# Two layers of cross-attention and top-two mixture-of-experts feed-forward

A Trainium2 kernel in raw Bass, and a series of changes to it. Each change is traced through the code, then its result is given.

The kernel runs two layers on one core, each a 16-head cross-attention of 1024 queries over 6404 keys followed by a mixture of eight experts. The tensor engine fills the scores for the maxima into banks 0 to 3 (`m_unit`), then per head and key tile writes scores into banks 4 to 6 and accumulates weighted values in bank 7 (`weigh`). The scalar engine turns scores into exponentials in the six-slot ring `probs` and copies bank 7 out in `evacuate`, while the vector engine reduces the maxima, normalizes and does the gating arithmetic. GpSimd writes the constant buffers once in `constants` and counts all but `ident_f` on the semaphore `rank`. Order between engines comes from semaphores alone: `mx_filled` and `mx_done` for the maxima banks, `scored`, `exp_done` and `pv_done` for scores and `probs`, and `o_raw` for bank 7.

## The inputs

The reference program's inputs, by name, type and shape:

~~~text
x: float32 [1, 1024, 128]
ctx_1024: float32 [1, 6404, 128]
mask_Bx1xSxS2_bf1: bool [1, 1, 1024, 6404]
g_xattn: float32 [2]
g_ffn: float32 [2]
L0_xattn_Wq: float32 [128, 128]
L0_xattn_bq: float32 [128]
L0_xattn_Wk: float32 [128, 128]
L0_xattn_bk: float32 [128]
L0_xattn_Wv: float32 [128, 128]
L0_xattn_bv: float32 [128]
L0_xattn_Wo: float32 [128, 128]
L0_xattn_bo: float32 [128]
L0_ffn_gamma: float32 [128]
L0_ffn_beta: float32 [128]
L0_ffn_Wg: float32 [8, 128]
L0_ffn_W1: float32 [8, 128, 512]
L0_ffn_b1: float32 [8, 512]
L0_ffn_W2: float32 [8, 512, 128]
L0_ffn_b2: float32 [8, 128]
L1_xattn_Wv: float32 [128, 128]
L1_xattn_bv: float32 [128]
L1_xattn_Wk: float32 [128, 128]
L1_xattn_bk: float32 [128]
L1_xattn_Wq: float32 [128, 128]
L1_xattn_bq: float32 [128]
L1_xattn_Wo: float32 [128, 128]
L1_xattn_bo: float32 [128]
L1_ffn_W1: float32 [8, 128, 512]
L1_ffn_b1: float32 [8, 512]
L1_ffn_W2: float32 [8, 256, 128]
L1_ffn_b2: float32 [8, 128]
L1_ffn_Wr: float32 [128, 8]
L1_ffn_br: float32 [8]
~~~

## The kernel

This version passes the check below. Parts that the changes do not touch are left out, as marked.

~~~python
from contextlib import ExitStack
import concourse.bass as bass
import numpy as np
from concourse import mybir
F32 = mybir.dt.float32
F32R = mybir.dt.float32r
BF16 = mybir.dt.bfloat16
F8 = mybir.dt.float8e5
U8 = mybir.dt.uint8
U16 = mybir.dt.uint16
I32 = mybir.dt.int32
ALU = mybir.AluOpType
ACT = mybir.ActivationFunctionType
AX = mybir.AxisListType
P = 128
C = 128
H = 16
HD = C // H
TQ = 1024
TK = 6404
QT = TQ // P
NFULL = TK // P
TAIL = TK - NFULL * P
NT = NFULL + 1
HALF = 512
E = 8
FF = 512
EPS = 1e-5
SCALE = float(HD) ** -0.5
MASKED = -1e20
PARTS = 2
KR = PARTS * PARTS * HD
ROWS_MAX = KR + 1
ROWS_EXP = KR + 3
HB = 64
KW = NT * P
KRING = 2
QRING = 3
VW = HD + 1
QG = 4
QGW = TQ // QG
KST = 3
PSLOTS = 6
EB = 3
LAG = 2
WARM = 5
KCH = -(-TK // HALF)
NPAIR = HALF // P
NU = KCH * NPAIR
AHEAD = 8
OUT_AT = 4
ROWS_AT = 47
K_GROUPS = [(0, 3), (3, 6), (6, 9), (9, KCH)]
def max_units(h):
    seq = [("max", h + 1, j) for j in range(AHEAD, NU)] if h + 1 < H else []
    seq += [("max", h + 2, j) for j in range(AHEAD)] if h + 2 < H else []
    if h:
        seq.insert(min(OUT_AT, len(seq)), ("out", h - 1, 0))
    steps = [[] for _ in range(NT)]
    for i, unit in enumerate(seq):
        steps[max(i * NT // max(len(seq), NT), OUT_AT if unit[0] == "out" else 0)].append(unit)
    return steps
FIRST_UNITS = [("max", 0, j) for j in range(NU)] + [("max", 1, j) for j in range(AHEAD)]
UNITS = FIRST_UNITS + [u for h in range(H) for step in max_units(h) for u in step] + [("out", H - 1, 0)]
UNIT_AT = {u: n for n, u in enumerate(UNITS)}
def score_units(h):
    steps = [[("score", h, 2 * t), ("score", h, 2 * t + 1)] for t in range(NT)]
    if h + 1 < H:
        steps[ROWS_AT].append(("rows", h + 1, 0))
    return steps
SCORES = [("rows", 0, 0)] + [u for h in range(H) for step in score_units(h) for u in step]
SCORE_AT = {u: n for n, u in enumerate(SCORES)}
MCH = 5
def width(t):
    return P if t < NFULL else TAIL
def block_kernel(nc, a, out):
    with ExitStack() as ctx:
        def sb(name, shape, dt=F32):
            return ctx.enter_context(nc.sbuf_tensor(name, shape, dt))
        sems = {}
        def sem(name):
            if name not in sems:
                sems[name] = ctx.enter_context(nc.semaphore(name))
            return sems[name]
        k_parts = [nc.dram_tensor(f"k_parts{l}", [C, PARTS, TK], F32, kind="Internal").ap() for l in range(2)]
        q_parts = [nc.dram_tensor(f"q_parts{l}", [C, PARTS, TQ], F32, kind="Internal").ap() for l in range(2)]
        gate_rows = [nc.dram_tensor(f"gate_rows{l}", [E, TQ], F32, kind="Internal").ap() for l in range(2)]
        ps = ctx.enter_context(nc.psum_tensor("ps", [P, 8, HALF], F32))
        def flat3(t):
            return t[:, :, :].rearrange("p a b -> p (a b)")
        ctx_t = sb("ctx_t", [P, TK])
# ... lines 92 to 95 left out
        gate_bc = k_ring[:, 0:E * TQ].bitcast(F32).rearrange("p (e q) -> p e q", e=E)
        v_all = sb("v_all", [P, NT, H, VW])
        probs = sb("probs", [P, PSLOTS, TQ])
        mask_stage = [flat3(probs)[:, n * MCH * TQ // 4:(n + 1) * MCH * TQ // 4].bitcast(U8) for n in range(2)]
        mask_junk = flat3(probs)[:, 3 * TQ:3 * TQ + MCH * TQ // 4].bitcast(BF16)
        h_ring = probs[:, 0:2, :].rearrange("p a (b c) -> p (a b) c", b=2)
        hg_ring = probs[:, 2:6, :].rearrange("p a (b c) -> p (a b) c", b=2)
        big = sb("big", [P, NT * TQ // 4])
        w1_0 = big[:, 0:E * FF].rearrange("p (e f) -> p e f", e=E)
        w2_0 = big[:, E * FF:2 * E * FF].rearrange("p (e t d) -> p e t d", e=E, t=4)
        mask_n = big[:, :].bitcast(F8).rearrange("p (t q) -> p t q", t=NT)
        spare = big[:, 2 * E * FF:]
        k_st = [of[:, 0:KST * PARTS * HALF].bitcast(F32R).rearrange("p (a b w) -> p a b w", a=KST, b=PARTS)
                for of in (flat3(probs)[:, 2 * TQ:], spare)]
        gate_t = spare[0:E, KST * PARTS * HALF:KST * PARTS * HALF + TQ]
        q_st = flat3(probs)[:, 0:2 * PARTS * HALF].bitcast(F32R).rearrange("p (a b w) -> p a b w", a=2, b=PARTS)
        x_t = spare[:, 0:TQ]
        y_t = probs[:, 1, :]
        x_n = y_t.rearrange("p (t c) -> p t c", c=C)
        x_sb = sb("x_sb", [P, QT, C])
        o_all = sb("o_all", [P, QT, C])
        x_ln = flat3(o_all).rearrange("p (t c) -> p t c", c=C)
        o_raw = sb("o_raw", [P, QGW])
        m_part = sb("m_part", [P, 2, 2, NPAIR, KCH])
        m_neg = sb("m_neg", [P, 2, NPAIR])
        m_pad = sb("m_pad", [P, NPAIR, P])
        r_den = sb("r_den", [P, QT])
        w_att = sb("w_att", [P, 2, 4, C])
        b_col = sb("b_col", [P, 2, 2])
        b_row = sb("b_row", [P, 2, 2, C])
        gb_row = sb("gb_row", [P, 2, C])
        w_gate = sb("w_gate", [P, 2, E])
        br_row = sb("br_row", [P, E])
        b1_col = sb("b1_col", [P, 2, E * 4])
        b2_sb = sb("b2_sb", [E, 2, C])
        g_raw = sb("g_raw", [P, 4])
        g_tanh = sb("g_tanh", [P, 4])
        ident_f = sb("ident_f", [P, P])
        neg_i = sb("neg_i", [P, P], BF16)
        ones_f = sb("ones_f", [P, 1])
        rank = sb("rank", [P, E])
        st = sb("st", [P, QT, 6])
        mv = sb("mv", [P, QT, 2])
        var_e = sb("var_e", [P, QT])
        std = sb("std", [P, QT])
        r_std = sb("r_std", [P, QT])
        ga_at = (KST * PARTS * HALF) + TQ
        ga = spare[:, ga_at:ga_at + 6 * QT * E].rearrange("p (n t e) -> p n t e", n=6, t=QT)
        gs = spare[:, ga_at + 6 * QT * E:ga_at + 6 * QT * E + 6 * QT].rearrange("p (n t) -> p n t", n=6)
        m_sum = sb("m_sum", [P, NFULL // MCH + 1])
        m_tot = sb("m_tot", [P, 1])
        flag_f = sb("flag_f", [1, 1])
        flag = sb("flag", [1, 1], I32)
        def mx(slot):
            return ps[:, 2 * slot:2 * slot + 2, :]
        def e_bank(unit):
            return 4 + SCORE_AT[unit] % EB
        def flat(ap):
            return ap.rearrange("p a b -> p (a b)")
        NCH = -(-TK // HALF)
        chunk_w = [min(HALF, TK - HALF * c) for c in range(NCH)]
        CTX_CHUNKS = [(0, 2 * HALF), (2 * HALF, 6 * HALF), (6 * HALF, TK)]
        ATT_IN, SMALL_IN = 8 * 16, 16 * 9
        K_IN, Q_IN = 4 * 16, 4 * 16
        RING_SET = 4 + 2 * KRING, 6 + 2 * KRING
        def attention_weights(eng, l):
            for w in "kqvo":
                eng.dma_start(w_att[:, l, "qkvo".index(w), :], a[f"w{w}{l}"]).then_inc(sem(f"att_w_in{l}"), 16)
            for n, w in enumerate("qk"):
                eng.dma_start(b_col[:, l, n:n + 1], a[f"b{w}{l}"]).then_inc(sem(f"att_w_in{l}"), 16)
            for n, w in enumerate("vo"):
                eng.dma_start(b_row[:, l, n, :], a[f"b{w}{l}"].partition_broadcast(P)).then_inc(sem(f"att_w_in{l}"), 16)
        def key_in(l, h, g):
            return sem(f"k_in_{h % KRING}_{g}"), K_IN * (l * (H // KRING) + h // KRING + 1)
        def query_in(l, h):
            return sem(f"q_in_{h % QRING}"), Q_IN * (l * len(range(h % QRING, H, QRING)) + h // QRING + 1)
        block = ctx.enter_context(nc.Block())
        @block.sync
        def _(sp):
# ... lines 175 to 188 left out
            def store_k(l):
                for c in range(NCH):
                    sp.wait_ge(sem(f"k_split{l}"), c + 1)
                    sp.dma_start(k_parts[l][:, :, HALF * c:HALF * c + chunk_w[c]],
                                 k_st[l][:, c % KST, :, 0:chunk_w[c]].bitcast(F32)).then_inc(sem(f"k_stored{l}_{c % KST}"), 16)
            def store_q(l):
                for half in range(2):
                    sp.wait_ge(sem(f"q_split{l}"), half + 1)
                    sp.dma_start(q_parts[l][:, :, HALF * half:HALF * half + HALF], q_st[:, half, :, :].bitcast(F32)).then_inc(sem(f"q_stored{l}"), 16)
# ... lines 198 to 220 left out
            def load_keys(l, h, g):
# ... lines 222 to 224 left out
                for half in range(2):
                    for part in range(PARTS):
                        row = HB * half + part * PARTS * HD
                        of = k_parts[l][h * HD:h * HD + HD, part:part + 1, k0:k1].rearrange("d o w -> o d w")
                        sp.dma_start(k_ring[row:row + PARTS * HD, off + k0:off + k1].bitcast(F32),
                                     of.broadcast_to([PARTS, HD, k1 - k0])).then_inc(key_in(l, h, g)[0], 16)
            def load_queries(l, h):
                off = h % QRING * HALF
                for half in range(2):
                    for b in range(PARTS):
                        row = HB * half + b * PARTS * HD
                        sp.dma_start(q_ring[row:row + PARTS * HD, off:off + HALF].bitcast(F32),
                                     q_parts[l][h * HD:h * HD + HD, :, HALF * half:HALF * half + HALF].rearrange("d a w -> a d w")
                                     ).then_inc(query_in(l, h)[0], 16)
            def ready(l, what):
                if what == "q":
                    sp.wait_ge(sem(f"q_stored{l}"), 16 * 2)
                else:
                    for n in range(KST):
                        sp.wait_ge(sem(f"k_stored{l}_{n}"), 16 * len(range(n, NCH, KST)))
# ... lines 245 to 260 left out
            def load_heads(l):
                for h in range(KRING, H):
                    if h >= QRING:
                        sp.wait_ge(sem(f"scored{l}"), SCORE_AT["score", h - QRING, 2 * NT - 1] + 1)
                        load_queries(l, h)
                    for g, (_, c1) in enumerate(K_GROUPS):
                        tile = min(4 * c1, NT) - 1
                        sp.wait_ge(sem(f"scored{l}"), SCORE_AT["score", h - KRING, 2 * tile + 1] + 1)
                        load_keys(l, h, g)
            def spread_gates(l):
                sp.wait_ge(sem(f"gate_t{l}"), 1)
                sp.dma_start(gate_rows[l], gate_t[:, :]).then_inc(sem(f"gate_out{l}"), 16)
                sp.wait_ge(sem(f"gate_out{l}"), 16)
                for e in range(E):
                    sp.dma_start(gate_bc[:, e, :], gate_rows[l][e:e + 1, :].rearrange("e q -> (e q)").partition_broadcast(P)
                                 ).then_inc(sem(f"gate_bc_{e}"), 16)
# ... lines 277 to 296 left out
            sp.wait_ge(sem("out_stored"), 16)
        @block.gpsimd
        def _(pool):
            chain = [0]
            def link(ins):
                chain[0] += 1
                ins.then_inc(sem("pool_chain"), 1)
                pool.wait_ge(sem("pool_chain"), chain[0])
            def set_ring(l):
                wide = E * TQ if l else KRING * KW
                if l:
                    pool.wait_ge(sem("gated0"), 2 * E * 4)
                cleared = []
                if l == 0:
                    cleared += [k_ring[row:row + 32, off + TK:off + KW] for row in (0, HB) for off in range(0, KRING * KW, KW)]
                    cleared += [q_ring[row:row + 32, :] for row in (KR, HB + KR)]
                for n, part in enumerate(cleared):
                    nc.gpsimd.memset(part.bitcast(F32), 0.0).then_inc(sem("ring_set"), 1)
                    pool.wait_ge(sem("ring_set"), n + 1)
                for n, row in enumerate((KR, HB + KR)):
                    nc.gpsimd.memset(k_ring[row:row + 32, 0:wide].bitcast(F32), 1.0).then_inc(sem("ring_set"), 1)
                    pool.wait_ge(sem("ring_set"), RING_SET[l] - 1 + n)
            def constants():
                link(nc.gpsimd.memset(ident_f[:, :], 0.0))
                nc.gpsimd.affine_select(out=ident_f[:, :], in_=ident_f[:, :], compare_op=ALU.not_equal, fill=1.0,
                                        base=0, pattern=[[-1, P]], channel_multiplier=1).then_inc(sem("ident"), 1)
                pool.wait_ge(sem("ident"), 1)
                set_ring(0)
                for e in range(E):
                    nc.gpsimd.memset(rank[:, e:e + 1], float(E - e)).then_inc(sem("rank"), 1)
                nc.gpsimd.memset(ones_f[:, :], 1.0).then_inc(sem("rank"), 1)
                nc.gpsimd.memset(m_pad[:, :, :], 0.0).then_inc(sem("rank"), 1)
                nc.gpsimd.tensor_scalar(neg_i[:, :], ident_f[:, :], MASKED, 0.0, ALU.mult, ALU.add).then_inc(sem("rank"), 1)
                pool.wait_ge(sem("rank"), E + 3)
            constants()
            set_ring(1)
        @block.scalar
        def _(act):
            A = nc.scalar.activation
            def project_k():
                for c in range(NCH):
                    w = chunk_w[c]
                    act.wait_ge(sem("k_proj0"), c + 1)
                    if c >= KST:
                        act.wait_ge(sem(f"k_stored0_{c % KST}"), 16 * (c // KST))
                    A(k_st[0][:, c % KST, 0, 0:w], ps[:, c % 2, 0:w], ACT.Identity, bias=b_col[:, 0, 1:2]).then_inc(sem("k_evac0"), 1)
            def set_v(c):
                n = min(4, NFULL - 4 * c)
                act.wait_ge(sem("v_proj0"), c + 1)
                bank = ps[:, 4 + c % 4, :].rearrange("p (t h d) -> p t h d", t=4, h=H)
                A(v_all[:, 4 * c:4 * c + n, :, 0:HD], bank[:, 0:n], ACT.Identity).then_inc(sem("v_set0"), 1)
                if c == NCH - 1:
                    act.wait_ge(sem("v_init"), 2)
                    A(v_all[0:TAIL, NFULL:NT, :, 0:HD], bank[0:TAIL, n:n + 1], ACT.Identity).then_inc(sem("v_set0"), 1)
            def std_of(tag):
                act.wait_ge(sem(f"var_{tag}"), 1)
                A(std[:, :], var_e[:, :], ACT.Sqrt).then_inc(sem(f"std_{tag}"), 1)
            def turned(tag, bank, dst):
                for half in range(2):
                    act.wait_ge(sem(f"turned_{tag}"), half + 1)
                    A(dst[:, HALF * half:HALF * half + HALF], ps[:, bank + half, :], ACT.Identity).then_inc(sem(f"copied_{tag}"), 1)
            def project_q(l):
                turned(f"q{l}", 4, x_t)
                for half in range(2):
                    act.wait_ge(sem(f"q_proj{l}"), half + 1)
                    A(q_st[:, half, 0, :], ps[:, 6 + half, :], ACT.Identity, bias=b_col[:, l, 0:1]).then_inc(sem(f"q_evac{l}"), 1)
            def sum_mask(c):
                act.wait_ge(sem(f"mask_in{c % 2}"), 16 * (c // 2 + 1))
                rows, n = (P, MCH * TQ // 2) if c < NFULL // MCH else (TAIL, TQ // 2)
                if c:
                    act.wait_ge(sem("mask_summed"), c)
                A(mask_junk[0:rows, 0:n], mask_stage[c % 2][0:rows, 0:2 * n].bitcast(U16), ACT.Copy,
                  accum_out=m_sum[0:rows, c:c + 1]).then_inc(sem("mask_summed"), 1)
            def evacuate(l, h):
                act.wait_ge(sem(f"pv_done{l}"), (h + 1) * NT)
                if h:
                    act.wait_ge(sem(f"mx_filled{l}"), UNIT_AT["out", h - 1, 0] + 1)
                A(o_raw[:, :], ps[:, 7, 0:QGW], ACT.Identity).then_inc(sem(f"o_raw{l}"), 1)
            def set_rows(l, unit):
                _, h, _ = unit
# ... lines 377 to 382 left out
            def exp_unit(l, unit):
                _, h, u = unit
                t, half = u // 2, u % 2
                k, n = width(t), h * NT + t
                if half == 0 and n >= PSLOTS:
                    act.wait_ge(sem(f"pv_done{l}"), n - PSLOTS + 1)
                act.wait_ge(sem(f"scored{l}"), SCORE_AT[unit] + 1)
                A(probs[0:k, n % PSLOTS, HALF * half:HALF * half + HALF], ps[0:k, e_bank(unit), :], ACT.Exp,
                  scale=SCALE).then_inc(sem(f"exp_done{l}"), 1)
            def exp_all(l):
# ... lines 393 to 403 left out
            def gates(l):
                act.wait_ge(sem(f"gate_in{l}"), 1)
                A(ga[:, 1, :, :], ga[:, 0, :, :], ACT.Exp).then_inc(sem(f"gate_exp{l}"), 1)
            def gates_turned(l):
                act.wait_ge(sem(f"gate_turned{l}"), 1)
                A(gate_t[:, :], flat(ps[0:E, 6:8, :]), ACT.Identity).then_inc(sem(f"gate_t{l}"), 1)
# ... lines 410 to 430 left out
            def y_out(l):
                for half in range(2):
                    act.wait_ge(sem(f"y_sum{l}"), half + 1)
                    A(y_t[:, HALF * half:HALF * half + HALF], ps[:, 4 + half, :], ACT.Identity).then_inc(sem(f"y_t{l}"), 1)
# ... lines 435 to 468 left out
        def _(dve):
            V = nc.vector
            chain = [0]
            def link(ins):
                chain[0] += 1
                ins.then_inc(sem("dve_chain"), 1)
                dve.wait_ge(sem("dve_chain"), chain[0])
            def note(ins):
                chain[0] += 1
                ins.then_inc(sem("dve_chain"), 1)
            def settle():
                dve.wait_ge(sem("dve_chain"), chain[0])
            def layer_norm(tag, src, dst, done=None):
# ... lines 482 to 490 left out
                for t in range(QT):
                    ins = V.tensor_scalar(dst[:, t, :], src[:, t, :], mv[:, t, 0:1], r_std[:, t:t + 1],
                                          ALU.subtract, ALU.mult)
                    ins.then_inc(sem(done), 1) if done else note(ins)
                settle()
            def low_half(parts, bank, bias, w):
                return V.scalar_tensor_tensor(out=parts[:, 1, 0:w], in0=bank[:, 0:w], scalar=bias,
                                              in1=parts[:, 0, 0:w].bitcast(F32), op0=ALU.add, op1=ALU.subtract)
            def split_keys():
                for c in range(NCH):
                    dve.wait_ge(sem("k_evac0"), c + 1)
                    low_half(k_st[0][:, c % KST, :, :], ps[:, c % 2, :], b_col[:, 0, 1:2], chunk_w[c]).then_inc(sem("k_split0"), 1)
            def next_keys_values():
                dve.wait_ge(sem("att_w_in1"), ATT_IN)
                for c in range(NCH):
# ... lines 506 to 514 left out
                    dve.wait_ge(sem("v_proj1"), c + 1)
                    dve.wait_ge(sem("pv_done0"), min((H - 1) * NT + 4 * c + 4, H * NT))
                    bank = ps[:, 2 + c % 2, :].rearrange("p (t h d) -> p t h d", t=4, h=H)
                    V.tensor_copy(v_all[:, 4 * c:4 * c + n, :, 0:HD], bank[:, 0:n]).then_inc(sem("v_set1"), 1)
                    if c == NCH - 1:
                        V.tensor_copy(v_all[0:TAIL, NFULL:NT, :, 0:HD], bank[0:TAIL, n:n + 1]).then_inc(sem("v_set1"), 1)
            def queries(l):
                for half in range(2):
                    dve.wait_ge(sem(f"q_evac{l}"), half + 1)
                    low_half(q_st[:, half, :, :], ps[:, 6 + half, :], b_col[:, l, 0:1], HALF).then_inc(sem(f"q_split{l}"), 1)
            def max_tile(l, n, h, j):
                c, p = j // NPAIR, j % NPAIR
                dve.wait_ge(sem(f"mx_filled{l}"), n + 1)
                V.tensor_reduce(m_part[:, h % 2, :, p, c], mx(n % 2)[:, :, 0:chunk_w[c]], AX.X, ALU.max
                                ).then_inc(sem(f"mx_done{l}"), 1)
            def whole_max(l, h):
                dve.wait_ge(sem(f"mx_done{l}"), UNIT_AT["max", h, NU - 1] + 1)
                V.tensor_reduce(m_neg[:, :, :], m_part[:, h % 2, :, :, :], AX.X, ALU.max, negate=True
                                ).then_inc(sem(f"m_whole{l}"), 1)
                dve.wait_ge(sem(f"m_whole{l}"), h + 1)
                if h:
                    dve.wait_ge(sem(f"scored{l}"), SCORE_AT["rows", h - 1, 0] + 1)
                of = m_neg[:, :, :].rearrange("p a b -> p b a")
                V.tensor_copy(m_pad[:, :, KR + 1:P:HB].bitcast(F32R), of).then_inc(sem(f"m_high{l}"), 1)
                dve.wait_ge(sem(f"m_high{l}"), h + 1)
                V.tensor_tensor(m_pad[:, :, KR + 2:P:HB], of, m_pad[:, :, KR + 1:P:HB], ALU.subtract
                                ).then_inc(sem(f"m_low{l}"), 1)
            def o_norm(l, n, h):
                o = mx(n % 2)[:, 0, 0:2 * P].rearrange("p (c g d) -> p c g d", c=2, g=QG)
                dve.wait_ge(sem(f"mx_filled{l}"), n + 1)
                V.reciprocal(r_den[:, :].rearrange("p (c g) -> p c g", c=2), o[:, :, :, HD]).then_inc(sem(f"r_den{l}"), 1)
                dve.wait_ge(sem(f"r_den{l}"), h + 1)
                V.tensor_tensor(o_all[:, :, h * HD:h * HD + HD].rearrange("p (g c) d -> p c g d", c=2), o[:, :, :, 0:HD],
                                r_den[:, :].rearrange("p (c g o) -> p c g o", c=2, o=1).broadcast_to([P, 2, QG, HD]),
                                ALU.mult).then_inc(sem(f"mx_done{l}"), 1)
            def maxima(l):
                dve.wait_ge(sem("rank"), E + 3)
                for n, (kind, h, j) in enumerate(UNITS[:-1]):
                    if kind == "out":
                        o_norm(l, n, h)
                    else:
                        max_tile(l, n, h, j)
                        if j == NU - 1:
                            whole_max(l, h)
                if l == 0:
                    next_keys_values()
                    total_mask()
                def add_bias(c0, c1):
                    V.tensor_tensor(o_all[:, :, c0:c1], o_all[:, :, c0:c1],
                                    b_row[:, l, 0:1, c0:c1].broadcast_to([P, QT, c1 - c0]), ALU.add
                                    ).then_inc(sem(f"o_biased{l}"), 1)
                dve.wait_ge(sem(f"mx_done{l}"), len(UNITS) - 1)
                add_bias(0, C - HD)
                o_norm(l, len(UNITS) - 1, H - 1)
                dve.wait_ge(sem(f"mx_done{l}"), len(UNITS))
                add_bias(C - HD, C)
            def attention_out(l):
                dve.wait_ge(sem("g_tanh"), 1)
                dve.wait_ge(sem(f"o_proj{l}"), 2)
                bias = b_row[:, l, 1:2, :].broadcast_to([P, QT, C])
                V.tensor_tensor(x_ln[:, :, :], flat(ps[:, 2:4, :]).rearrange("p (t c) -> p t c", c=C), bias, ALU.add
                                ).then_inc(sem(f"att_added{l}"), 1)
                dve.wait_ge(sem(f"att_added{l}"), 1)
                link(V.scalar_tensor_tensor(out=flat(x_sb), in0=flat(x_ln), scalar=g_tanh[:, l:l + 1], in1=flat(x_sb),
                                            op0=ALU.mult, op1=ALU.add))
            def total_mask():
                n = NFULL // MCH
                dve.wait_ge(sem("mask_summed"), n + 1)
                link(V.tensor_scalar(m_sum[:, 0:n], m_sum[:, 0:n], -257.0 * MCH * TQ / 2, None, ALU.add))
                link(V.tensor_scalar(m_sum[0:TAIL, n:n + 1], m_sum[0:TAIL, n:n + 1], -257.0 * TQ / 2, None, ALU.add))
                link(V.tensor_reduce(m_tot[:, :], m_sum[:, 0:n], AX.X, ALU.add))
                V.tensor_tensor(m_tot[0:TAIL, :], m_tot[0:TAIL, :], m_sum[0:TAIL, n:n + 1], ALU.add).then_inc(sem("mask_tot"), 1)
            def set_flag():
                dve.wait_ge(sem("mask_all"), 1)
                link(V.tensor_scalar(flag_f[:, :], ps[0:1, 7, 0:1], -0.5, None, ALU.is_lt))
                V.tensor_copy(flag[:, :], flag_f[:, :]).then_inc(sem("flag_ready"), 1)
            def top_two(l):
                logit, prob, tmp, one1, gate, one2 = (ga[:, n, :, :] for n in range(6))
                def spread(n):
                    return gs[:, n, :].rearrange("p (t o) -> p t o", o=1).broadcast_to([P, QT, E])
                rank_b = rank[:, :].rearrange("p (o e) -> p o e", o=1).broadcast_to([P, QT, E])
                raw = ps[:, 7, 0:QT * E].rearrange("p (t e) -> p t e", e=E)
                dve.wait_ge(sem(f"logits{l}"), 1)
                dve.wait_ge(sem("rank"), E + 3)
                if l:
                    link(V.tensor_tensor(tmp, raw, br_row[:, :].rearrange("p (o e) -> p o e", o=1).broadcast_to([P, QT, E]), ALU.add))
                else:
                    link(V.tensor_copy(tmp, raw))
                link(V.tensor_reduce(gs[:, 0, :], tmp, AX.X, ALU.max))
                V.tensor_tensor(logit, tmp, spread(0), ALU.subtract).then_inc(sem(f"gate_in{l}"), 1)
                dve.wait_ge(sem(f"gate_exp{l}"), 1)
                pick, low = tmp, -3e38
                if l == 0:
                    link(V.tensor_reduce(gs[:, 1, :], prob, AX.X, ALU.add))
                    link(V.reciprocal(gs[:, 2, :], gs[:, 1, :]))
                    link(V.tensor_tensor(prob, prob, spread(2), ALU.mult))
                    pick, low = prob, -4.0
                def first_best(values, one, n):
                    link(V.tensor_reduce(gs[:, n, :], values, AX.X, ALU.max))
                    link(V.tensor_tensor(one, values, spread(n), ALU.is_equal))
                    link(V.tensor_tensor(one, one, rank_b, ALU.mult))
                    link(V.tensor_reduce(gs[:, n, :], one, AX.X, ALU.max))
                    link(V.tensor_tensor(one, rank_b, spread(n), ALU.is_equal))
                def value_at(one, n):
                    link(V.tensor_tensor(gate, prob, one, ALU.mult))
                    link(V.tensor_reduce(gs[:, n, :], gate, AX.X, ALU.add))
# ... lines 621 to 660 left out
            def ffn_out(l):
# ... lines 662 to 666 left out
                V.scalar_tensor_tensor(out=flat(x_sb), in0=y, scalar=g_tanh[:, 2 + l:3 + l], in1=flat(x_sb),
                                       op0=ALU.mult, op1=ALU.add).then_inc(sem(f"ffn_done{l}" if l == 0 else "x_final"), 1)
            def turn_mask():
                dve.wait_ge(sem("flag_ready"), 1)
                with dve.If(dve.value_load(flag[0:1, 0:1], min_val=0, max_val=1) > 0):
                    V.memset(big[:, NFULL * TQ // 4:], 0.0).then_inc(sem("mask_tail"), 1)
                    for c in range(NFULL // MCH + 1):
# ... lines 674 to 676 left out
                        V.tensor_scalar(mask_n[0:rows, c * MCH:c * MCH + n, :],
                                        mask_stage[0][0:rows, 0:n * TQ].rearrange("p (t q) -> p t q", t=n), -1.0, 1.0,
                                        ALU.mult, ALU.add, saturate=False).then_inc(sem("mask_turned"), 1)
                with dve.Else():
                    dve.nop()
            V.memset(v_all[:, :, :, HD:VW], 1.0).then_inc(sem("v_init"), 1)
            V.memset(v_all[:, NFULL:NT, :, 0:HD], 0.0).then_inc(sem("v_init"), 1)
            dve.wait_ge(sem("x_in"), 16)
            layer_norm("q0", x_sb, x_n, "xn_q0")
# ... lines 686 to 693 left out
            link(V.tensor_tensor(x_n[:, :, :], x_n[:, :, :], gb_row[:, 0:1, :].broadcast_to([P, QT, C]), ALU.mult))
            V.tensor_tensor(x_n[:, :, :], x_n[:, :, :], gb_row[:, 1:2, :].broadcast_to([P, QT, C]), ALU.add).then_inc(sem("xn_f0"), 1)
            top_two(0)
            gate_experts0()
# ... lines 698 to 709 left out
        def _(pe):
            def keys(l, c):
                w = chunk_w[c]
                if l == 0:
                    for c0, _ in CTX_CHUNKS:
                        if c * HALF == c0:
                            pe.wait_ge(sem(f"ctx_in{c0}"), 16)
                if c >= 2:
                    pe.wait_ge(sem(f"k_split{l}"), c - 1)
                pe.matmul(ps[:, c % 2, 0:w], w_att[:, l, 1, :], ctx_t[:, HALF * c:HALF * c + w],
                          start=True, stop=True).then_inc(sem(f"k_proj{l}"), 1)
            def values(l, c, bank, banks):
                if c >= banks:
                    pe.wait_ge(sem(f"v_set{l}"), c - banks + 1)
                for t in range(4 * c, min(4 * c + 4, NT)):
                    mm = pe.matmul(ps[0:width(t), bank + c % banks, P * (t % 4):P * (t % 4) + P],
                                   ctx_t[:, P * t:P * t + width(t)], w_att[:, l, 2, :], start=True, stop=True)
                mm.then_inc(sem(f"v_proj{l}"), 1)
            def turn(tag, src, bank, after, n):
                for t in range(QT):
                    if t == 0 or n == QT:
                        pe.wait_ge(sem(after), n if n != QT else t + 1)
                    mm = pe.transpose(ps[:, bank + t // 4, P * (t % 4):P * (t % 4) + P], src(t), ident_f[:, :])
                    if t % 4 == 3:
                        mm.then_inc(sem(f"turned_{tag}"), 1)
            def queries(l):
                turn(f"q{l}", lambda t: x_n[:, t, :], 4, f"xn_q{l}", QT)
                for half in range(2):
                    pe.wait_ge(sem(f"copied_q{l}"), half + 1)
                    pe.matmul(ps[:, 6 + half, :], w_att[:, l, 0, :], x_t[:, HALF * half:HALF * half + HALF],
                              start=True, stop=True).then_inc(sem(f"q_proj{l}"), 1)
            def score(l, unit, masked):
                kind, h, u = unit
# ... lines 743 to 757 left out
                if masked:
                    pe.matmul(bank, neg_i[:, :], mask_n[:, t, HALF * half:HALF * half + HALF], start=True, stop=False)
                pe.matmul(bank, k_ring[row:row + ROWS_EXP, koff:koff + P], q_ring[row:row + ROWS_EXP, qoff:qoff + HALF],
                          start=not masked, stop=True).then_inc(sem(f"scored{l}"), 1)
            def max_tile(l, n, h, j, masked):
                c, p = j // NPAIR, j % NPAIR
# ... lines 764 to 769 left out
                for half in range(2):
                    row, bank = HB * half, mx(n % 2)[:, half, :]
                    if masked:
                        for t in range(4 * c, min(4 * c + 4, NT)):
                            at = P * (t - 4 * c)
                            pe.matmul(bank[:, at:at + width(t)], mask_n[:, t, HALF * half + P * p:HALF * half + P * p + P],
                                      neg_i[:, 0:width(t)], start=(t == 4 * c), stop=False)
                    mm = pe.matmul(bank[:, 0:w], q_ring[row:row + ROWS_MAX, qoff:qoff + P], k_ring[row:row + ROWS_MAX, koff:koff + w],
                                   start=not masked, stop=True)
                mm.then_inc(sem(f"mx_filled{l}"), 1)
            def turn_out(l, n, h):
                pe.wait_ge(sem(f"o_raw{l}"), h + 1)
                for c in range(2):
                    mm = pe.transpose(mx(n % 2)[:, 0, P * c:P * c + P], o_raw[:, P * c:P * c + P], ident_f[:, :])
                mm.then_inc(sem(f"mx_filled{l}"), 1)
            def m_unit(l, unit, masked):
                kind, h, j = unit
                n = UNIT_AT[unit]
                if n >= 2:
                    pe.wait_ge(sem(f"mx_done{l}"), n - 1)
                if kind == "out":
                    turn_out(l, n, h)
                else:
                    max_tile(l, n, h, j, masked)
            def weigh(l, h, t):
                k, n = width(t), h * NT + t
                if t == 0 and h:
                    pe.wait_ge(sem(f"o_raw{l}"), h)
                pe.wait_ge(sem(f"exp_done{l}"), SCORE_AT["score", h, 2 * t + 1] + 1)
                for g in range(QG):
                    mm = pe.matmul(ps[32 * g:32 * g + VW, 7, 0:QGW], v_all[0:k, t, h, :], probs[0:k, n % PSLOTS, QGW * g:QGW * g + QGW],
                                   start=(t == 0), stop=(t == NT - 1))
                mm.then_inc(sem(f"pv_done{l}"), 1)
            def next_layer(c):
                if c == 0:
                    pe.wait_ge(sem("att_w_in1"), ATT_IN)
                    pe.wait_ge(sem("mx_done0"), len(UNITS) - 1)
                keys(1, c)
                values(1, c, 2, 2)
            def warm(bank):
                pe.matmul(ps[:, bank, :], neg_i[:, :], flat3(probs)[:, 0:HALF // 2].bitcast(BF16), start=True, stop=True)
            def attention(l, masked):
                for i, unit in enumerate(FIRST_UNITS):
                    m_unit(l, unit, masked)
                    if i >= NU + 3:
                        for n in range(WARM):
                            warm(5 + n % 2)
                    if l == 0 and i % 4 == 3 and i // 4 < NCH:
                        values(0, i // 4, 4, 4)
                    if i == NU + 2:
                        if l == 0:
                            pe.wait_ge(sem("v_set0"), NCH + 1)
                            pe.wait_ge(sem("v_init"), 2)
                        for at in range(0, QGW, P):
                            pe.matmul(ps[:, 7, at:at + P], ident_f[:, :], ident_f[:, :], start=True, stop=True)
                        score(l, ("rows", 0, 0), masked)
                for h in range(H):
                    for t, (units, scores) in enumerate(zip(max_units(h), score_units(h))):
                        for unit in scores:
                            score(l, unit, masked)
                        for unit in units:
                            m_unit(l, unit, masked)
                        if l == 0 and h == H - 1 and t >= 4 + LAG and (t - LAG) % 4 == 0:
                            next_layer((t - LAG) // 4 - 1)
                        n = h * NT + t - LAG
                        if n >= 0:
                            weigh(l, n // NT, n % NT)
                for t in range(NT - LAG, NT):
                    weigh(l, H - 1, t)
                if l == 0:
                    next_layer(NCH - 1)
                    pe.wait_ge(sem("k_split1"), NCH)
                    pe.wait_ge(sem("v_set1"), NCH + 1)
                m_unit(l, UNITS[-1], masked)
            def attention_out(l):
                turn(f"o{l}", lambda t: o_all[:, t, :], 0, f"o_biased{l}", 2)
                for t in range(QT):
                    if t % 4 == 0:
                        pe.wait_ge(sem(f"copied_o{l}"), t // 4 + 1)
                    mm = pe.matmul(ps[:, 2 + t // 4, P * (t % 4):P * (t % 4) + P], x_t[:, P * t:P * t + P], w_att[:, l, 3, :],
                                   start=True, stop=True)
                    if t % 4 == 3:
                        mm.then_inc(sem(f"o_proj{l}"), 1)
            def gating(l):
                turn(f"f{l}", lambda t: x_n[:, t, :], 0, f"xn_f{l}", (1, QT)[l])
                pe.wait_ge(sem("small_in"), SMALL_IN)
                for t in range(QT):
                    if t % 4 == 0:
                        pe.wait_ge(sem(f"copied_f{l}"), t // 4 + 1)
                    mm = pe.matmul(ps[:, 7, E * t:E * t + E], x_t[:, P * t:P * t + P], w_gate[:, l, :], start=True, stop=True)
                mm.then_inc(sem(f"logits{l}"), 1)
            def turn_gates(l):
                pe.wait_ge(sem(f"gates{l}"), 1)
                for t in range(QT):
                    mm = pe.transpose(ps[0:E, 6 + t // 4, P * (t % 4):P * (t % 4) + P], ga[:, 4, t, :], ident_f[:, :])
                mm.then_inc(sem(f"gate_turned{l}"), 1)
            def experts(l):
                w1, w2, nd = (w1_0, w2_0, 4) if l == 0 else (w1_1, w2_1, 2)
                pe.wait_ge(sem(f"experts_in{l}"), 32)
                def up(u):
                    e, half = u // 2, u % 2
                    for t in range(4):
# ... lines 872 to 878 left out
                        pe.matmul(ps[:, t, :], w1[:, e, P * t:P * t + P], x_t[:, HALF * half:HALF * half + HALF],
                                  start=True, stop=True).then_inc(sem(f"hidden{l}"), 1)
                def down(u):
                    e, half = u // 2, u % 2
                    for t in range(nd):
                        n = nd * u + t
                        pe.wait_ge(sem(f"gated{l}"), n + 1)
                        mm = pe.matmul(ps[:, 4 + half, :], w2[:, e, t, :], hg_ring[:, n % 8, :],
                                       start=(e == 0 and t == 0), stop=False)
                        mm.then_inc(sem(f"down{l}"), 1)
                for u in range(2 * E):
# ... lines 890 to 896 left out
                for half in range(2):
                    mm = pe.matmul(ps[:, 4 + half, :], b2_sb[:, l, :], gate_t[:, HALF * half:HALF * half + HALF],
                                   start=False, stop=True)
                    mm.then_inc(sem(f"y_sum{l}"), 1)
            def y_out(l):
                for t in range(QT):
                    if t % 4 == 0:
                        pe.wait_ge(sem(f"y_t{l}"), t // 4 + 1)
                    mm = pe.transpose(ps[:, t // 4, P * (t % 4):P * (t % 4) + P], y_t[:, P * t:P * t + P], ident_f[:, :])
                    if t % 4 == 3:
                        mm.then_inc(sem(f"turned_y{l}"), 1)
            pe.wait_ge(sem("ident"), 1)
            pe.wait_ge(sem("att_w_in0"), ATT_IN)
            queries(0)
            for c in range(NCH):
                keys(0, c)
            attention(0, False)
            pe.wait_ge(sem("mask_tot"), 1)
            pe.wait_ge(sem("rank"), E + 3)
            pe.matmul(ps[0:1, 7, 0:1], m_tot[:, :], ones_f[:, :], start=True, stop=True).then_inc(sem("mask_all"), 1)
            attention_out(0)
            gating(0)
            experts(0)
            y_out(0)
            queries(1)
            pe.wait_ge(sem("flag_ready"), 1)
            with pe.If(pe.value_load(flag[0:1, 0:1], min_val=0, max_val=1) > 0):
                pe.wait_ge(sem("mask_turned"), NFULL // MCH + 1)
                attention(1, True)
            with pe.Else():
                attention(1, False)
            attention_out(1)
            gating(1)
            experts(1)
            y_out(1)
def kernel(x, ctx_1024, mask_Bx1xSxS2_bf1, g_xattn, g_ffn, **w):
    import concourse.bacc as bacc
    from concourse.bass_utils import run_bass_kernel_spmd
    nc = bacc.Bacc("TRN2", target_bir_lowering=False, num_devices=1)
    lay = np.ascontiguousarray
    arrays = {
# ... lines 938 to 944 left out
    for l in range(2):
        for n in "qkvo":
            arrays[f"w{n}{l}"] = lay(np.asarray(w[f"L{l}_xattn_W{n}"]).T)
            bias = np.asarray(w[f"L{l}_xattn_b{n}"])
            arrays[f"b{n}{l}"] = lay(bias.reshape(C, 1) if n in "qk" else bias)
        arrays[f"w1_{l}"] = lay(w[f"L{l}_ffn_W1"])
        arrays[f"w2_{l}"] = lay(w[f"L{l}_ffn_W2"])
# ... lines 952 to 954 left out
    args = {n[3:]: nc.dram_tensor(n, v.shape, mybir.dt.from_np(v.dtype), kind="ExternalInput").ap() for n, v in arrays.items()}
    out = nc.dram_tensor("out", [TQ, C], F32, kind="ExternalOutput").ap()
# ... lines 957 to 960 left out
~~~

## The check

Each version is built for the chip and then run in the instruction-level simulator with its race detector on. The run must end, and the outputs must be finite and agree with the reference within bounds. A version can fail by a data race (a PSUM bank conflict among them), a semaphore race, a deadlock, NaN or inf, wrong values, a read of memory that it has not written, or a refusal by the build. The simulator fills memory that was never written with NaN and refuses most reads of bytes that still belong to an earlier tile.

## Change 1, to the kernel above

~~~diff
--- before.py
+++ after.py
@@ -132,6 +132,7 @@
         g_tanh = sb("g_tanh", [P, 4])
         ident_f = sb("ident_f", [P, P])
         neg_i = sb("neg_i", [P, P], BF16)
+        zeros = sb("zeros", [P, VW + 1], BF16)
         ones_f = sb("ones_f", [P, 1])
         rank = sb("rank", [P, E])
         st = sb("st", [P, QT, 6])
@@ -326,8 +327,9 @@
                     nc.gpsimd.memset(rank[:, e:e + 1], float(E - e)).then_inc(sem("rank"), 1)
                 nc.gpsimd.memset(ones_f[:, :], 1.0).then_inc(sem("rank"), 1)
                 nc.gpsimd.memset(m_pad[:, :, :], 0.0).then_inc(sem("rank"), 1)
+                nc.gpsimd.memset(zeros[:, :], 0.0).then_inc(sem("rank"), 1)
                 nc.gpsimd.tensor_scalar(neg_i[:, :], ident_f[:, :], MASKED, 0.0, ALU.mult, ALU.add).then_inc(sem("rank"), 1)
-                pool.wait_ge(sem("rank"), E + 3)
+                pool.wait_ge(sem("rank"), E + 4)
             constants()
             set_ring(1)
         @block.scalar
@@ -548,7 +550,7 @@
                                 r_den[:, :].rearrange("p (c g o) -> p c g o", c=2, o=1).broadcast_to([P, 2, QG, HD]),
                                 ALU.mult).then_inc(sem(f"mx_done{l}"), 1)
             def maxima(l):
-                dve.wait_ge(sem("rank"), E + 3)
+                dve.wait_ge(sem("rank"), E + 4)
                 for n, (kind, h, j) in enumerate(UNITS[:-1]):
                     if kind == "out":
                         o_norm(l, n, h)
@@ -808,6 +810,10 @@
                 values(1, c, 2, 2)
             def warm(bank):
                 pe.matmul(ps[:, bank, :], neg_i[:, :], flat3(probs)[:, 0:HALF // 2].bitcast(BF16), start=True, stop=True)
+            def keep_warm():
+                for g in range(QG):
+                    pe.matmul(ps[32 * g:32 * g + VW, 7, QGW:2 * QGW], zeros[:, 0:VW], neg_i[:, :].rearrange("p (o q) -> p o q", o=1).broadcast_to([P, 2, P]),
+                              start=False, stop=True, skip_group_check=True)
             def attention(l, masked):
                 for i, unit in enumerate(FIRST_UNITS):
                     m_unit(l, unit, masked)
@@ -834,6 +840,8 @@
                         n = h * NT + t - LAG
                         if n >= 0:
                             weigh(l, n // NT, n % NT)
+                            if n % NT < NT - 1:
+                                keep_warm()
                 for t in range(NT - LAG, NT):
                     weigh(l, H - 1, t)
                 if l == 0:
@@ -912,7 +920,7 @@
                 keys(0, c)
             attention(0, False)
             pe.wait_ge(sem("mask_tot"), 1)
-            pe.wait_ge(sem("rank"), E + 3)
+            pe.wait_ge(sem("rank"), E + 4)
             pe.matmul(ps[0:1, 7, 0:1], m_tot[:, :], ones_f[:, :], start=True, stop=True).then_inc(sem("mask_all"), 1)
             attention_out(0)
             gating(0)
~~~

The change adds a zeroed buffer `zeros`, raises three of the four `rank` waits to `E + 4`, and issues `keep_warm` matmuls into bank 7 after most `weigh` calls. Two things are to be checked: whether `zeros` and `neg_i` are complete before the first `keep_warm` reads them, and whether `keep_warm` leaves the `weigh` sums intact and stays clear of the read of bank 7 in `evacuate`.

`constants` gives `rank` eight increments for `rank` and one each for `ones_f`, `m_pad`, `zeros` and `neg_i`: 12 = `E + 4`. `maxima` waits for all 12 before its first `max_tile`, so `mx_done0` of 1 implies both buffers are written. The first `keep_warm` stands behind 60 `FIRST_UNITS`, whose last `m_unit` waited for `mx_done0` of 58. Its reads are ordered. `top_two` asks for 11, later on the same vector queue.

`weigh` fills columns 0 to 255 of bank 7, `keep_warm` 256 to 511. The Trainium skill's PSUM page says that a matmul clears written-bits, over its bank and quadrants, only when it starts a group; `keep_warm` has `start=False`. It writes zero times finite `neg_i` into columns 256 to 511, and the sums stand.

`evacuate` waits for `pv_done` of (h + 1) * 51. The guard `n % NT < NT - 1` puts a head's last `keep_warm` before tile 50, and matmuls complete in program order (the Trainium skill, TensorE page). The next head's first one follows `weigh` of tile 0, which waits for `o_raw`. The read is clear of both.

Verdict: it passes the check.

Result: the version passed the check.

## Change 2, on top of change 1

~~~diff
--- before.py
+++ after.py
@@ -44,6 +44,8 @@
 EB = 3
 LAG = 2
 WARM = 5
+DENSE = 3
+DENSE_AT = (0, 1, 2, 3, NT - 4, NT - 3, NT - 2)
 KCH = -(-TK // HALF)
 NPAIR = HALF // P
 NU = KCH * NPAIR
@@ -597,7 +599,7 @@
                 rank_b = rank[:, :].rearrange("p (o e) -> p o e", o=1).broadcast_to([P, QT, E])
                 raw = ps[:, 7, 0:QT * E].rearrange("p (t e) -> p t e", e=E)
                 dve.wait_ge(sem(f"logits{l}"), 1)
-                dve.wait_ge(sem("rank"), E + 3)
+                dve.wait_ge(sem("rank"), E + 4)
                 if l:
                     link(V.tensor_tensor(tmp, raw, br_row[:, :].rearrange("p (o e) -> p o e", o=1).broadcast_to([P, QT, E]), ALU.add))
                 else:
@@ -840,7 +842,7 @@
                         n = h * NT + t - LAG
                         if n >= 0:
                             weigh(l, n // NT, n % NT)
-                            if n % NT < NT - 1:
+                            for _ in range(DENSE if n % NT in DENSE_AT else 0):
                                 keep_warm()
                 for t in range(NT - LAG, NT):
                     weigh(l, H - 1, t)
@@ -920,7 +922,7 @@
                 keys(0, c)
             attention(0, False)
             pe.wait_ge(sem("mask_tot"), 1)
-            pe.wait_ge(sem("rank"), E + 4)
+            pe.wait_ge(sem("rank"), E + 3)
             pe.matmul(ps[0:1, 7, 0:1], m_tot[:, :], ones_f[:, :], start=True, stop=True).then_inc(sem("mask_all"), 1)
             attention_out(0)
             gating(0)
~~~

The change issues `keep_warm` three times at the key tiles in `DENSE_AT` only, raises the `rank` wait in `top_two` to `E + 4` and lowers the tensor engine's to `E + 3`. Two things are to be checked: whether `ones_f` is complete when the `mask_all` matmul reads it, and whether every `keep_warm` burst is ordered against the read of bank 7 in `evacuate`.

The increments in `constants` are eight for `rank`, `ones_f` as the ninth, then `m_pad`, `zeros` and `neg_i` as the twelfth. The tensor engine's own wait asks for 11. Directly before it stands `pe.wait_ge(sem("mask_tot"), 1)`, an increment from `total_mask`, which the vector engine runs inside `maxima(0)` after that function's wait for all 12. So `mask_tot` carries the completion of `ones_f` to the `mask_all` matmul. The 12 that `top_two` asks for is reached too.

`NT` is 51, so `DENSE_AT` is (0, 1, 2, 3, 47, 48, 49). `evacuate` reads once `pv_done` is (h + 1) * 51, given by the last matmul of tile 50. The burst of tile 49 is issued before it, and the Trainium skill's TensorE page states that matmuls complete in program order. The next head's first burst follows `weigh` of its tile 0, which waits for `o_raw`. Head 15 leaves the loop at tile 48, and its two remaining `weigh` calls carry no burst. Every burst is ordered against the read.

Verdict: it passes the check.

Result: the version passed the check.

## Change 3, on top of change 2

~~~diff
--- before.py
+++ after.py
@@ -842,8 +842,6 @@
                         n = h * NT + t - LAG
                         if n >= 0:
                             weigh(l, n // NT, n % NT)
-                            for _ in range(DENSE if n % NT in DENSE_AT else 0):
-                                keep_warm()
                 for t in range(NT - LAG, NT):
                     weigh(l, H - 1, t)
                 if l == 0:
@@ -922,7 +920,7 @@
                 keys(0, c)
             attention(0, False)
             pe.wait_ge(sem("mask_tot"), 1)
-            pe.wait_ge(sem("rank"), E + 3)
+            pe.wait_ge(sem("rank"), E + 4)
             pe.matmul(ps[0:1, 7, 0:1], m_tot[:, :], ones_f[:, :], start=True, stop=True).then_inc(sem("mask_all"), 1)
             attention_out(0)
             gating(0)
~~~

The change removes the `keep_warm` calls from `attention`, leaving the function and `zeros` in place, and raises the tensor engine's `rank` wait before the `mask_all` matmul to `E + 4`. Two things are to be checked: whether the `weigh` sums in bank 7 are right without the writes of `keep_warm`, and whether the `rank` increments in `constants` reach the count that the tensor engine waits for.

`weigh` starts each head with `start=(t == 0)`, which overwrites columns 0 to 255 of bank 7, and adds tiles 1 to 50. The four groups `g` lie on partitions 32 * g to 32 * g + 8, one quadrant each, so no start clears another group's bits. `keep_warm` wrote columns 256 to 511 with zero products and fed nothing into these sums. `evacuate` reads all 128 partitions of columns 0 to 255. The rows between the groups were written by the two `ident_f` matmuls at unit `NU + 2` = 54, so without `keep_warm` the read still meets only written data.

`constants` keeps the memset of `zeros`, so the increments are 8 for `rank` plus `ones_f`, `m_pad`, `zeros` and `neg_i`: 12. The tensor engine asks for `E + 4` = 12, as do `maxima` and `top_two`, and GpSimd needs no other engine between these writes. All three waits pass. `maxima` still holds `mx_done0` back until the twelfth increment, so `warm` at unit 55 reads a finished `neg_i`.

Verdict: it passes the check.

Result: the version passed the check.
